# A change to a kernel

A Trainium2 kernel in raw Bass. Each change is traced through the code before it is run; then its result is given, and at the end why.

## The inputs

From the reference program:

~~~python
kernel_name = 'mk_metaformer_d2_conv_nchw512_r2_2c0a2f'
~~~

The reference program's inputs, by name, type and shape:

~~~text
x: float32 [4, 256, 32, 32]
L0_conv_norm_g: float32 [256]
L0_conv_norm_b: float32 [256]
L0_conv_in_proj_w: float32 [256, 64]
L0_conv_conv_w: float32 [128, 4]
L0_conv_conv_b: float32 [128]
L0_conv_x_proj_w: float32 [36, 128]
L0_conv_dt_proj_w: float32 [128, 4]
L0_conv_dt_proj_b: float32 [128]
L0_conv_A_log: float32 [128, 16]
L0_conv_D_param: float32 [128]
L0_conv_out_proj_w: float32 [64, 128]
L0_conv_proj_w: float32 [256, 256]
L0_conv_proj_b: float32 [256]
L0_conv_skip_scale: float32 [1]
L0_ffn_kernel: float32 [256, 256]
L0_ffn_bias: float32 [256]
L0_ffn_input_scale: float32 [1]
L0_ffn_kernel_scale: float32 [1]
L0_ffn_output_grad_scale: float32 [1]
L1_conv_gn_gamma: float32 [256]
L1_conv_gn_beta: float32 [256]
L1_conv_wq: float32 [256, 256]
L1_conv_bq: float32 [256]
L1_conv_wk: float32 [256, 256]
L1_conv_bk: float32 [256]
L1_conv_wv: float32 [256, 256]
L1_conv_bv: float32 [256]
L1_conv_wp: float32 [256, 256]
L1_conv_bp: float32 [256]
L1_ffn_gate_w: float32 [8, 256]
L1_ffn_w1: float32 [8, 1024, 256]
L1_ffn_b1: float32 [8, 1024]
L1_ffn_w2: float32 [8, 256, 1024]
L1_ffn_b2: float32 [8, 256]
~~~

## The kernel

This version passes the check below. Parts that the changes do not touch are left out, as marked.

~~~python
from contextlib import ExitStack
import concourse.bass as bass
from concourse import mybir
F32 = mybir.dt.float32
BF16 = mybir.dt.bfloat16
U32 = mybir.dt.uint32
ALU = mybir.AluOpType
ACT = mybir.ActivationFunctionType
AX_X = mybir.AxisListType.X
P = 128
B, C, L = 4, 256, 1024
CT = C // P
NH = 2
HL = L // NH
NC = 4
DM = C // NC
DI = 128
NS = 16
TAPS = 4
NI = NC * NS
NB = L // P
E = 8
HID = 1024
HB = HID // P
LNS = 5
FP8_MAX = 448.0
# ... lines 27 to 32 stand in the diff
RING = 4
R_DIF, R_CHOSEN, R_ALL = 12, 13, 40
def build_front(nc, t, x3_dram, xm_rows, logits):
    with ExitStack() as ctx:
        def sb(name, shape, dt=F32):
            return ctx.enter_context(nc.sbuf_tensor(f"{name}_sb", shape, dt))
        def sem(name):
            return ctx.enter_context(nc.semaphore(name))
        psum = ctx.enter_context(nc.psum_tensor("psum", [P, 8, 512], F32))
        ident = sb("ident", [P, P])
        mean_w = sb("mean_w", [P, P])
        group_w = sb("group_w", [P, P])
        sel = sb("sel", [P, 2 * NS, P], BF16)
        in_w = sb("in_w", [P, 2, 2 * DI])
        conv_in_w = sb("conv_in_w", [P, 2, TAPS, DI])
        xproj_dt = sb("xproj_dt", [4, DI])
        dtw = sb("dtw", [4, DI])
        dt_w = sb("dt_w", [P, DI])
        bc_w = sb("bc_w", [P, P])
        outp_w = sb("outp_w", [P, DM])
        proj_w = sb("proj_w", [P, CT, C])
        ffn_w = sb("ffn_w", [P, CT, C])
        ffn_q = sb("ffn_q", [P, CT, C], BF16)
        qk_w = sb("qk_w", [P, CT, 2 * C])
        v_w = sb("v_w", [P, CT, C])
        p_w = sb("p_w", [P, CT, C])
        gate_w = sb("gate_w", [P, CT, E])
        qk_b = sb("qk_b", [P, 2 * C])
        cols = sb("cols", [P, 24])
        NG, NBB, PB, FB, GG, GB, BV, BP_ = (cols[:, 2 * i:2 * i + 2] for i in range(8))
        dcols = sb("dcols", [P, 4])
        scal = sb("scal", [P, 8])
        alog = sb("alog", [P, NS])
        a_neg = sb("a_neg", [P, NS])
        fbias_b = sb("fbias_b", [P, CT], BF16)
        fbias = sb("fbias", [P, CT])
# ... lines 69 to 74 stand in the diff
        X = sb("X", [P, CT, L])
        X1 = sb("X1", [P, CT, L])
        X2 = sb("X2", [P, CT, L])
        T = sb("T", [P, CT, L])
        SQ = sb("SQ", [P, CT, L])
        STD = sb("STD", [P, L])
        RSTD = sb("RSTD", [P, L])
        PAD = 4
        XN = sb("XN", [P, CT, PAD + L])
        XC = sb("XC", [P, NC, L])
        SZ = sb("SZ", [P, NC, L])
        DT = sb("DT", [P, NC, L])
        DTX = sb("DTX", [P, NC, L])
        BCS = sb("BCS", [P, NC, L], BF16)
# ... lines 89 to 91 left out
        HC = sb("HC", [P, 2, L])
        YF = sb("YF", [P, L])
        YM = T
        sel_f32 = XC[:, :, :].rearrange("p c l -> p (c l)").rearrange("p (s m) -> p s m", m=P)
# ... lines 96 to 101 stand in the diff
        V = SZ[:, 0:2, :]
        CTXT = SZ[:, 2:4, :]
        XG = DT[:, 0:2, :]
        H5 = DT[:, 2:4, :]
        ATT = DTX[:, 0, 0:2 * C].rearrange("p (a d) -> p a d", a=CT)
        ATTT = DTX[:, 1, 0:2 * C].rearrange("p (a d) -> p a d", a=CT)
# ... lines 108 to 111 left out
        def halves(ap):
            return ap.rearrange("p (h n) -> p h n", h=NH)
        w_loaded = sem("w_loaded")
        prep_dve = sem("prep_dve")
        prep_act = sem("prep_act")
# ... lines 117 to 125 stand in the diff
        brep_ready = sem("brep_ready"); dbx_ready = sem("dbx_ready"); da_ready = sem("da_ready")
        h_ready = sem("h_ready"); crep_ready = sem("crep_ready"); hc_ready = sem("hc_ready"); ysum_done = sem("ysum_done")
        y_read = sem("y_read"); yf_ready = sem("yf_ready"); op_ready = sem("op_ready"); ym_done = sem("ym_done")
        pj_ready = sem("pj_ready"); x1_done = sem("x1_done")
        q_step = sem("q_step"); ff_ready = sem("ff_ready"); ff_done = sem("ff_done"); x2_done = sem("x2_done")
        g_sum_ready = sem("g_sum_ready"); g_mean_ready = sem("g_mean_ready"); g_cent = sem("g_cent")
        g_sq_ready = sem("g_sq_ready"); g_var_ready = sem("g_var_ready"); g_std_ready = sem("g_std_ready")
        g_step = sem("g_step"); xg_ready = sem("xg_ready")
        qk_ready = sem("qk_ready"); qk_done = sem("qk_done"); v_ready = sem("v_ready"); v_done = sem("v_done")
        sc_ready = sem("sc_ready"); sm_step = sem("sm_step"); sm_exp = sem("sm_exp"); att_done = sem("att_done")
        at_ready = sem("at_ready"); at_done = sem("at_done"); cx_ready = sem("cx_ready"); cx_done = sem("cx_done")
        po_ready = sem("po_ready"); xh_done = sem("xh_done"); x3_done = sem("x3_done")
        stored = sem("stored")
        tm_ready = sem("tm_ready"); tm_done = sem("tm_done"); gate_ready = sem("gate_ready"); gate_done = sem("gate_done")
        block = ctx.enter_context(nc.Block())
        loads = [
            (ident[:, :], t["c_ident"]), (mean_w[:, :], t["c_mean"]), (group_w[:, :], t["c_group"]),
            (sel_f32, t["c_sel"]), (conv_rep[:, :, :], t["conv_rep"]),
            (xproj_dt[:, :], t["xproj"][0:4, :]), (dtw[:, :], t["dtwT"]),
            (in_w[0:DM, 0, :], t["in_wT"]), (in_w[DM:P, 1, :], t["in_wT"]),
            (bc_w[:, :], t["bc_wT"]), (outp_w[:, :], t["outpT"]),
            (proj_w[:, :, :], t["projT"]), (ffn_w[:, :, :], t["ffn_k"]),
            (qk_w[:, :, 0:C], t["wqT"]), (qk_w[:, :, C:2 * C], t["wkT"]), (v_w[:, :, :], t["wvT"]),
            (p_w[:, :, :], t["wpT"]), (gate_w[:, :, :], t["gateT"]), (qk_b[:, :], t["qk_b"]),
            (cols[:, 0:16], t["cols"]), (dcols[:, 0:3], t["dcols"]), (scal[:, 0:3], t["scal"]),
# ... lines 151 to 153 left out
        @block.sync
        def _(sp):
            for dst, src in loads:
                sp.dma_start(dst, src).then_inc(w_loaded, 16)
# ... lines 158 to 164 stand in the diff
                sp.wait_ge(x1_done, b * 4)
                sp.dma_start(X[:, :, :], t["x"][b]).then_inc(x_loaded, 16)
                store(b - 1)
            store(B - 1)
            sp.wait_ge(stored, B * 32)
        @block.tensor
        def _(pe):
            def mm(o, lhsT, rhs, start, stop, **k):
                return nc.tensor.matmul(o, lhsT, rhs, start=start, stop=stop, **k)
# ... lines 174 to 191 stand in the diff
                        for c in range(CT):
                            i = mm(psum[:, bank(2 * o + h), :], w[:, c, o * P:(o + 1) * P],
                                   src[:, c, h * HL:(h + 1) * HL], c == 0, c == CT - 1)
                        i.then_inc(done, 1)
            pe.wait_ge(w_loaded, W_ALL)
            mm(psum[:, 0, 0:DI], xproj_dt[:, :], dtw[:, :], True, True).then_inc(prep_pe, 1)
            pe.wait_ge(prep_dve, PREP_DVE)
            with pe.Fori(0, B) as b:
# ... lines 200 to 234 stand in the diff
                    for h in range(NH):
                        m = mm(psum[:, h, :], sel[:, s, :], BCS[:, c, h * HL:(h + 1) * HL], True, True)
                    m.then_inc(brep_ready, 1)
                def c_rows(c, s, i, first=False):
                    if not first:
                        pe.wait_ge(hc_ready, i)
                    for h in range(NH):
                        m = mm(psum[:, 2 + h, :], sel[:, NS + s, :], BCS[:, c, h * HL:(h + 1) * HL], True, True)
                    m.then_inc(crep_ready, 1)
                def sum_states(slot, i, first, last):
                    pe.wait_ge(hc_ready, i + 1)
                    for h in range(NH):
                        m = mm(psum[:, 4 + h, :], ident[:, :], HC[:, slot, h * HL:(h + 1) * HL], first, last,
                               skip_group_check=True)
                    m.then_inc(ysum_done, 1)
                def out_proj(c):
                    pe.wait_ge(yf_ready, b * NC + c + 1)
                    if c:
                        pe.wait_ge(ym_done, b * NC + c)
# ... lines 254 to 260 left out
                for c in range(NC):
# ... lines 262 to 268 left out
                    if c:
                        pe.wait_ge(y_read, b * NC + c)
# ... lines 271 to 285 left out
                pe.wait_ge(ym_done, b * NC + NC)
# ... lines 287 to 296 left out
                mm(psum[:, 6, 0:2], group_w[:, :], g_sum, True, True).then_inc(g_mean_ready, 1)
                pe.wait_ge(g_sq_ready, b * 2 + 2)
                mm(psum[:, 7, 0:2], group_w[:, :], g_sq, True, True).then_inc(g_var_ready, 1)
                pe.wait_ge(xg_ready, b * 2 + 2)
                for n in range(NB):
                    if n >= 4:
                        pe.wait_ge(qk_done, b * NB + n - 3)
# ... lines 304 to 314 left out
                pe.wait_ge(qk_done, b * NB + NB)
                for a in range(CT):
                    for n in range(NB):
                        i = mm(psum[:, a, 0:C], QKT[:, n, a * P:(a + 1) * P], QKT[:, n, C:2 * C], n == 0, n == NB - 1)
                    i.then_inc(sc_ready, 1)
                pe.wait_ge(att_done, b * 2 + 2)
                for a in range(CT):
                    for d in range(CT):
                        i = nc.tensor.transpose(psum[:, 2, (2 * d + a) * P:(2 * d + a + 1) * P],
                                                ATT[:, a, d * P:(d + 1) * P], ident[:, :])
# ... lines 325 to 327 left out
                for a in range(CT):
                    for h in range(NH):
                        u = 2 * a + h
                        for d in range(CT):
                            i = mm(psum[:, (3 + u) % 6, :], ATTT[:, d, a * P:(a + 1) * P], V[:, d, h * HL:(h + 1) * HL],
                                   d == 0, d == CT - 1)
                        i.then_inc(cx_ready, 1)
                pe.wait_ge(cx_done, b * 4 + 4)
# ... lines 336 to 342 stand in the diff
                                                T[:, c, n * P:(n + 1) * P], ident[:, :])
                    if n % 4 == 3:
                        i.then_inc(tm_ready, 1)
                for n in range(NB):
                    for c in range(CT):
# ... lines 348 to 354 stand in the diff
            def layer_norm(k, b, eps, var_scale=1.0):
                n = (b * LNS + k) * 2
                for h in range(NH):
                    s = slice(h * HL, (h + 1) * HL)
# ... lines 359 to 370 stand in the diff
            act.wait_ge(w_loaded, W_ALL)
# ... lines 372 to 402 stand in the diff
                    def decay(s, d, free):
                        if free is not None:
                            act.wait_ge(h_ready, free)
                        nc.scalar.activation(DA[:, d, :], DT[:, c, :], ACT.Exp,
                                             scale=a_neg[:, bass.ds(s, 1)]).then_inc(da_ready, 1)
                    decay(0, 0, i - 1 if c else None)
                    decay(1, 1, i if c else None)
# ... lines 410 to 424 stand in the diff
                                         accum_out=g_sq[:, c:c + 1]).then_inc(g_sq_ready, 1)
                act.wait_ge(g_var_ready, b + 1)
                nc.scalar.activation(g_std, psum[:, 7, 0:2], ACT.Sqrt, bias=eps5[:, :]).then_inc(g_std_ready, 1)
                for u in range(4):
                    o, h = u // 2, u % 2
                    act.wait_ge(v_ready, b * 4 + u + 1)
                    nc.scalar.activation(V[:, o, h * HL:(h + 1) * HL], psum[:, 4 + u % 2, :], ACT.Identity,
                                         bias=BV[:, o:o + 1]).then_inc(v_done, 1)
                act.wait_ge(sm_step, b * 3 + 2)
                for a in range(CT):
                    nc.scalar.activation(ATT[:, a, :], psum[:, a, 0:C], ACT.Exp, scale=float(C) ** -0.5,
                                         bias=s_neg[:, a:a + 1], accum_out=s_sum[:, a:a + 1]).then_inc(sm_exp, 1)
                act.wait_ge(at_ready, b + 1)
                nc.scalar.activation(ATTT[:, :, :], psum[:, 2, :].rearrange("p (a d) -> p a d", a=CT),
                                     ACT.Copy).then_inc(at_done, 1)
                for u in range(4):
# ... lines 441 to 451 stand in the diff
            v = nc.vector
            def layer_norm(k, b, src, dst):
                n = (b * LNS + k) * 2
                for h in range(NH):
                    s = slice(h * HL, (h + 1) * HL)
                    dve.wait_ge(ln_mean, n + h + 1)
                    v.tensor_tensor(T[:, :, s], src[:, :, s],
# ... lines 459 to 469 stand in the diff
                steps[0] += 1
                i.then_inc(prep_dve, 1)
                dve.wait_ge(prep_dve, steps[0])
            def round_fp8(val, mag, dst, inv_scale, done):
                done(v.tensor_scalar(val, val, inv_scale, FP8_MAX, ALU.mult, ALU.min))
                done(v.tensor_scalar(val, val, -FP8_MAX, None, ALU.max))
                done(v.tensor_scalar(mag.bitcast(U32), val.bitcast(U32), 0x7F800000, None, ALU.bitwise_and))
                done(v.tensor_scalar(mag, mag, FP8_MIN_NORMAL, ROUND_AT, ALU.max, ALU.mult))
                done(v.tensor_tensor(val, val, mag, ALU.add))
                done(v.tensor_tensor(dst, val, mag, ALU.subtract))
            def log1p(n, e, relu, dst):
                lo, r, hi = RSTD[:, :], H[:, 0, :], H[:, 1, :]
                done = [0]
                def step(i):
                    done[0] += 1
                    i.then_inc(sp_step, 1)
                    dve.wait_ge(sp_step, n * SP_STEPS + done[0])
                step(v.scalar_tensor_tensor(lo, e, LOG_SERIES, e, ALU.is_lt, ALU.mult))
                step(v.tensor_scalar(r, lo, -1.0 / 4, None, ALU.mult))
                step(v.scalar_tensor_tensor(r, r, 1.0 / 3, lo, ALU.add, ALU.mult))
                step(v.scalar_tensor_tensor(r, r, -1.0 / 2, lo, ALU.add, ALU.mult))
                step(v.scalar_tensor_tensor(r, r, 1.0, lo, ALU.add, ALU.mult))
                dve.wait_ge(sp_ln, n + 1)
                step(v.scalar_tensor_tensor(hi, e, LOG_SERIES, STD[:, :], ALU.is_ge, ALU.mult))
                step(v.tensor_tensor(r, r, hi, ALU.add))
                v.tensor_tensor(dst, relu, r, ALU.add).then_inc(dt_done, 1)
# ... lines 496 to 501 stand in the diff
            for par in range(2):
                lo = DM * (1 - par)
                prep(v.memset(in_w[lo:lo + DM, par, :], 0.0))
            for par in range(2):
                prep(v.tensor_tensor(conv_in_w[:, par, :, :], in_w[:, par, 0:DI].unsqueeze(1).broadcast_to((P, TAPS, DI)),
                                     conv_rep[:, :, :], ALU.mult))
            dve.wait_ge(prep_pe, 1)
            prep(v.tensor_copy(dt_w[:, :], psum[:, 0, 0:DI]))
            dve.wait_ge(prep_act, 1)
            prep(v.tensor_scalar(a_neg[:, :], a_neg[:, :], -1.0, None, ALU.mult))
            prep(v.reciprocal(scal[:, 3:5], scal[:, 1:3]))
            prep(v.tensor_tensor(scal[:, 5:6], scal[:, 1:2], scal[:, 2:3], ALU.mult))
            prep(v.tensor_copy(fbias_b[:, :], FB))
            prep(v.tensor_copy(fbias[:, :], fbias_b[:, :]))
            fw = SQ[:, 0, 0:CT * C].rearrange("p (c o) -> p c o", c=CT)
            round_fp8(ffn_w[:, :, :], fw, ffn_q[:, :, :], scal[:, 4:5], prep)
            assert steps[0] == PREP_DVE
            with dve.Fori(0, B) as b:
                dve.wait_ge(x_loaded, b * 16 + 16)
# ... lines 521 to 534 stand in the diff
                    dve.wait_ge(bc_split, n * 4 + 3)
# ... lines 536 to 542 stand in the diff
                dve.wait_ge(bc_split, b * 4 * NC + 4 * NC)
                b0 = b * NI
                def drive(c, slot, i, again=True):
                    if again:
                        dve.wait_ge(h_ready, i - 1)
                    dve.wait_ge(brep_ready, i + 1)
                    v.tensor_tensor(halves(DBX[:, slot, :]), brep, halves(DTX[:, c, :]), ALU.mult).then_inc(dbx_ready, 1)
                def scan(slot, i, again=True):
# ... lines 551 to 554 left out
                    v.tensor_tensor_scan(H[:, slot, :], DA[:, slot, :], DBX[:, slot, :], 0.0, ALU.mult,
                                         ALU.add).then_inc(h_ready, 1)
                def read_out(slot, i):
                    dve.wait_ge(h_ready, i + 1)
                    dve.wait_ge(crep_ready, i + 1)
                    v.tensor_tensor(halves(HC[:, slot, :]), crep, halves(H[:, slot, :]), ALU.mult).then_inc(hc_ready, 1)
                def gate(c):
                    n = b * NC + c
# ... lines 563 to 565 left out
                    v.scalar_tensor_tensor(halves(YF[:, :]), halves(XC[:, c, :]), dcols[:, 2:3], ysum, ALU.mult,
                                           ALU.add).then_inc(y_read, 1)
                    dve.wait_ge(y_read, n + 1)
                    v.tensor_tensor(YF[:, :], YF[:, :], SZ[:, c, :], ALU.mult).then_inc(yf_ready, 1)
                def skip(c):
                    dve.wait_ge(op_ready, b * NC + c + 1)
                    p0 = DM * (c % 2)
                    v.scalar_tensor_tensor(halves(YM[p0:p0 + DM, c // 2, :]), halves(xn[p0:p0 + DM, c // 2, :]),
                                           scal[p0:p0 + DM, 0:1], psum[p0:p0 + DM, 6:8, :], ALU.mult,
                                           ALU.add).then_inc(ym_done, 1)
                drive(0, 0, b0, again=False)
                for c in range(NC):
# ... lines 578 to 595 left out
                    if c + 1 < NC:
# ... lines 597 to 602 left out
                gate(NC - 1)
                skip(NC - 1)
                dve.wait_ge(ym_done, b * NC + NC)
                layer_norm(1, b, YM, T)
                for u in range(4):
                    o, h = u // 2, u % 2
                    s = slice(h * HL, (h + 1) * HL)
                    dve.wait_ge(pj_ready, b * 4 + u + 1)
                    v.scalar_tensor_tensor(X1[:, o, s], psum[:, u, :], PB[:, o:o + 1], X[:, o, s], ALU.add,
# ... lines 612 to 618 stand in the diff
                    i.then_inc(q_step, 1)
                    dve.wait_ge(q_step, b * 6 + qs[0])
                round_fp8(T[:, :, :], SQ[:, :, :], QB, scal[:, 3:4], q_done)
                dve.wait_ge(ff_done, b * 4 + 4)
# ... lines 623 to 629 stand in the diff
                v.tensor_copy(g_mean, psum[:, 6, 0:2]).then_inc(g_step, 1)
                dve.wait_ge(g_step, b * 3 + 1)
                for c in range(CT):
                    v.tensor_scalar(XG[:, c, :], H5[:, c, :], g_mean[:, c:c + 1], None, ALU.subtract).then_inc(g_cent, 1)
                dve.wait_ge(g_std_ready, b + 1)
                v.reciprocal(g_rs, g_std).then_inc(g_step, 1)
                dve.wait_ge(g_step, b * 3 + 2)
                v.tensor_tensor(g_sc, g_rs, GG, ALU.mult).then_inc(g_step, 1)
                dve.wait_ge(g_step, b * 3 + 3)
                for c in range(CT):
                    v.tensor_scalar(XG[:, c, :], XG[:, c, :], g_sc[:, c:c + 1], GB[:, c:c + 1], ALU.mult,
                                    ALU.add).then_inc(xg_ready, 1)
                for n in range(NB):
                    dve.wait_ge(qk_ready, b * NB + n + 1)
                    v.tensor_tensor(QKT[:, n, :], psum[:, n % 4, :], qk_b[:, :], ALU.add).then_inc(qk_done, 1)
                dve.wait_ge(sc_ready, b * 2 + 2)
                v.tensor_reduce(s_max, psum[:, 0:2, 0:C], AX_X, ALU.max).then_inc(sm_step, 1)
                dve.wait_ge(sm_step, b * 3 + 1)
                v.tensor_scalar(s_neg, s_max, -(float(C) ** -0.5), None, ALU.mult).then_inc(sm_step, 1)
                dve.wait_ge(sm_exp, b * 2 + 2)
                v.reciprocal(s_rec, s_sum).then_inc(sm_step, 1)
                dve.wait_ge(sm_step, b * 3 + 3)
                for a in range(CT):
                    v.tensor_scalar(ATT[:, a, :], ATT[:, a, :], s_rec[:, a:a + 1], None, ALU.mult).then_inc(att_done, 1)
                dve.wait_ge(xh_done, b + 1)
                for u in range(4):
                    o, h = u // 2, u % 2
                    s = slice(h * HL, (h + 1) * HL)
                    dve.wait_ge(po_ready, b * 4 + u + 1)
                    v.scalar_tensor_tensor(X2[:, o, s], psum[:, u, :], BP_[:, o:o + 1], X2[:, o, s], ALU.add,
                                           ALU.add).then_inc(x3_done, 1)
# ... lines 661 to 668 stand in the diff
    import numpy as np
    f = {k: np.asarray(v) for k, v in inp.items()}
    a = {}
    def by_tile(w):
        return np.ascontiguousarray(w.reshape(w.shape[0] // P, P, w.shape[1]).transpose(1, 0, 2))
    def cols(v):
        return v.reshape(-1, P).T
    c = "L0_conv_"
    a["x"] = np.ascontiguousarray(f["x"].reshape(B, CT, P, L).transpose(0, 2, 1, 3))
    a["conv_rep"] = np.ascontiguousarray(np.broadcast_to(f[c + "conv_w"].T, (P, TAPS, DI)))
    a["xproj"] = f[c + "x_proj_w"]
    a["dtwT"] = np.ascontiguousarray(f[c + "dt_proj_w"].T)
    a["in_wT"] = np.ascontiguousarray(f[c + "in_proj_w"].T)
    a["bc_wT"] = np.ascontiguousarray(np.tile(f[c + "x_proj_w"][4:36], (4, 1)).T)
    a["outpT"] = np.ascontiguousarray(f[c + "out_proj_w"].T)
    a["projT"] = by_tile(f[c + "proj_w"].T)
# ... lines 685 to 717 left out
def build_moe(nc, t, x3_dram, xm_rows, y_rows, logits, out):
    with ExitStack() as ctx:
        def sb(name, shape, dt=F32):
            return ctx.enter_context(nc.sbuf_tensor(f"{name}_sb", shape, dt))
        def sem(name):
            return ctx.enter_context(nc.semaphore(name))
        psum = ctx.enter_context(nc.psum_tensor("psum_moe", [P, 8, 512], F32))
        ident = sb("m_ident", [P, P])
# ... lines 726 to 732 left out
        before = sb("before", [P, P])
# ... lines 734 to 762 left out
        c_loaded = sem("c_loaded"); w_loaded = sem("w_loaded"); x3_loaded = [sem(f"x3_loaded{k}") for k in range(2)]
        route = sem("route"); route_exp = sem("route_exp"); rank_ready = sem("rank_ready")
        onehot_ready = sem("onehot_ready"); onehot_used = sem("onehot_used"); onehot_hi = sem("onehot_hi"); tab_done = sem("tab_done")
        ix_ready = sem("ix_ready"); indices_there = sem("indices_there")
        xg_ready = [sem(f"xg_ready{k}") for k in range(RING)]
        t1_ready = sem("t1_ready"); xgt_done = sem("xgt_done"); m1_ready = sem("m1_ready"); hg_done = sem("hg_done")
        t2_ready = sem("t2_ready"); gelu_done = sem("gelu_done"); m2_ready = sem("m2_ready"); y_copied = sem("y_copied")
        y_stored = [sem(f"y_stored{k}") for k in range(2)]
        iy_ready = sem("iy_ready"); yg_ready = [sem(f"yg_ready{k}") for k in range(2)]
        o_half = sem("o_half"); o_ready = sem("o_ready"); ot_ready = sem("ot_ready"); o_done = sem("o_done")
        out_stored = sem("out_stored")
# ... lines 774 to 779 left out
        def _(sp):
            for d, s in consts:
                sp.dma_start(d, s).then_inc(c_loaded, 16)
            for e in range(E):
                sp.dma_start(W1[:, e, :, :], t["w1T"][e]).then_inc(w_loaded, 16)
                sp.dma_start(W2[:, e, :, :], t["w2T"][e]).then_inc(w_loaded, 16)
            rows = y_rows.rearrange("(t p) c -> t p c", p=P)
            with sp.Fori(0, NT // 2) as i:
                for k in range(2):
                    sp.wait_ge(y_copied, i * 2 + k + 1)
                    sp.dma_start(rows[i * 2 + k], YS[:, k, :]).then_inc(y_stored[k], 16)
            for k in range(2):
                sp.dma_start(X3[:, k, :, :], x3_dram[k]).then_inc(x3_loaded[k], 16)
            for b in range(B):
                sp.wait_ge(o_done, b * NB + NB)
                sp.dma_start(out[b], X3[:, b % 2, :, :]).then_inc(out_stored, 16)
                if b + 2 < B:
                    sp.wait_ge(out_stored, b * 16 + 16)
                    sp.dma_start(X3[:, b % 2, :, :], x3_dram[b + 2]).then_inc(x3_loaded[b % 2], 16)
            sp.wait_ge(out_stored, B * 16)
        @block.gpsimd
        def _(pool):
            def gather(tile, k):
                nc.gpsimd.tensor_copy(IX[:, k:k + 1], TAB[:, bass.ds(tile, 1)]).then_inc(ix_ready, 1)
                pool.wait_ge(ix_ready, tile + 1)
                pool.sem_inc(indices_there, 1)
                pool.indirect_dma_start(XG[:, k, :], None, xm_rows,
                                        bass.IndirectOffsetOnAxis(ap=IX[:, k:k + 1], axis=0)).then_inc(xg_ready[k], 16)
# ... lines 808 to 816 left out
            def gather_results(n, k):
                for j in range(2):
                    nc.gpsimd.tensor_copy(IY[:, k, j:j + 1], SLOT[:, j, bass.ds(n, 1)]).then_inc(iy_ready, 1)
                pool.wait_ge(iy_ready, n * 2 + 2)
                pool.sem_inc(indices_there, 1)
                for j, y in enumerate((Y1, Y2)):
                    pool.indirect_dma_start(y[:, k, :], None, y_rows,
                                            bass.IndirectOffsetOnAxis(ap=IY[:, k, j:j + 1], axis=0)).then_inc(yg_ready[k], 16)
# ... lines 825 to 831 left out
        def _(pe):
            def mm(o, lhsT, rhs, start, stop, **k):
                return nc.tensor.matmul(o, lhsT, rhs, start=start, stop=stop, **k)
# ... lines 835 to 838 left out
            mm(psum[:, 1, 0:NG_ * E], ones[:, :], flat, True, True).then_inc(rank_ready, 1)
# ... lines 840 to 876 left out
            pe.wait_ge(w_loaded, 2 * E * 16)
# ... lines 878 to 906 left out
        def _(act):
            act.wait_ge(c_loaded, C_ALL)
            act.wait_ge(route, R_DIF)
            nc.scalar.activation(EX[:, :], DIF[:, :], ACT.Exp).then_inc(route_exp, 1)
            act.wait_ge(route, R_ALL)
            def tile_out(tile, k, free):
                e = act.value_load(TE[0:1, bass.ds(tile, 1)], min_val=0, max_val=E - 1)
                act.wait_ge(t2_ready, tile + 1)
                for j in range(HB):
                    m = nc.scalar.activation(HGT[:, j, :], psum[:, 2 + j // 4, (j % 4) * P:(j % 4 + 1) * P], ACT.Gelu,
                                             bias=b1[:, bass.ds(e, 1), j])
# ... lines 918 to 921 left out
                nc.scalar.activation(YS[:, k, :], psum[:, 4, 0:C], ACT.Copy).then_inc(y_copied, 1)
# ... lines 923 to 928 left out
        def _(dve):
# ... lines 930 to 986 left out
            for g in range(8):
# ... lines 988 to 990 left out
                v.tensor_tensor(OLO[:, g % 2, :, :], iota_p[:, :].unsqueeze(1).broadcast_to((P, 8, P)),
                                lo[:, s].unsqueeze(2).broadcast_to((P, 8, P)), ALU.is_equal).then_inc(onehot_ready, 1)
                v.tensor_tensor(OHI[:, g % 2, :, :], iota_p[:, 0:NT].unsqueeze(1).broadcast_to((P, 8, NT)),
                                hi[:, s].unsqueeze(2).broadcast_to((P, 8, NT)), ALU.is_equal).then_inc(onehot_hi, 1)
                dve.wait_ge(onehot_hi, g + 1)
                tok = token[:, 8 * (g % 4):8 * (g % 4) + 8].unsqueeze(2).broadcast_to((P, 8, NT))
                v.tensor_tensor(OHI[:, g % 2, :, :], OHI[:, g % 2, :, :], tok, ALU.mult).then_inc(onehot_ready, 1)
            dve.wait_ge(onehot_used, 8)
            v.tensor_copy(TAB[:, :], psum[:, 2, 0:NT]).then_inc(tab_done, 1)
            def rows_turned(tile, k2):
                dve.wait_ge(t1_ready, tile + 1)
                v.tensor_copy(XGT[:, k2, :, :].rearrange("p c m -> p (c m)"), psum[:, 6, 0:C]).then_inc(xgt_done, 1)
            def hidden(tile):
                dve.wait_ge(m1_ready, tile + 1)
                v.tensor_copy(HG.rearrange("p (h n) -> p h n", h=NH), psum[:, 0:2, :]).then_inc(hg_done, 1)
# ... lines 1006 to 1016 left out
            with dve.Fori(0, B // 2) as bb:
                for b2_ in range(2):
                    for n in range(NB):
                        k = n % 2
                        g = bb * (2 * NB) + (b2_ * NB + n)
                        dve.wait_ge(yg_ready[k], bb * (2 * NB * 16) + (b2_ * NB + n - k + 2) * 16)
                        v.tensor_scalar(O[:, k, :], Y1[:, k, :], P1[:, bass.ds(g, 1)], None, ALU.mult).then_inc(o_half, 1)
                        dve.wait_ge(o_half, g + 1)
                        v.scalar_tensor_tensor(O[:, k, :], Y2[:, k, :], P2[:, bass.ds(g, 1)], O[:, k, :], ALU.mult,
                                               ALU.add).then_inc(o_ready, 1)
# ... lines 1027 to 1030 left out
                        v.tensor_tensor(x, psum[:, 5 + 2 * k, 0:C].rearrange("p (c m) -> p c m", c=CT), x,
                                        ALU.add).then_inc(o_done, 1)
def kernel(**inputs):
# ... lines 1034 to 1043 left out
    with nc.sbuf_tensor("logits_sb", [P, NG_, E], F32) as logits:
# ... lines 1045 to 1049 left out
~~~

## The check

Each version is built for the chip and then run in the instruction-level simulator with its race detector on. The run must end, and the outputs must be finite and agree with the reference within bounds. A version can fail by a data race, a semaphore race, a deadlock, NaN or inf, wrong values, a read of memory that it has not written, or a refusal by the build. The simulator fills memory that was never written with NaN and refuses most reads of bytes that still belong to an earlier tile.

## Change 1, to the kernel above

~~~diff
--- before.py
+++ after.py
@@ -27,6 +27,7 @@
 FP8_MIN_NORMAL = 2.0 ** -6
 LOG_SERIES = 1.0 / 64
 SP_STEPS = 7
+INV_POW = 1.0 / C ** 2
 ROUND_AT = 1.5 * 2.0 ** 20
 NG_ = B * NB
 NT = 2 * B * L // P + E
@@ -69,6 +70,11 @@
         eps6 = sb("eps6", [P, 1])
         eps65 = sb("eps65", [P, 1])
         eps5 = sb("eps5", [P, 1])
+        eps6_n = sb("eps6_n", [P, 1])
+        eps65_n = sb("eps65_n", [P, 1])
+        eps5_n = sb("eps5_n", [P, 1])
+        std_t = sb("std_t", [P, NB])
+        rstd_t = sb("rstd_t", [P, NB])
         small = sb("small", [P, 32])
         g_sum, g_mean, g_sq, g_std, g_rs, g_sc = (small[:, 2 * i:2 * i + 2] for i in range(6))
         s_max, s_neg, s_sum, s_rec = (small[:, 12 + 2 * i:14 + 2 * i] for i in range(4))
@@ -96,6 +102,7 @@
         conv_rep = SQ[:, 1, 0:TAPS * DI].rearrange("p (k d) -> p k d", k=TAPS)
         xn = XN[:, :, PAD:]
         R1 = YF
+        DIAG = STD
         QB = DA[:, :, :].rearrange("p a l -> p (a l)").bitcast(BF16)[:, 0:CT * L].rearrange("p (c l) -> p c l", c=CT)
         QKT = XC[:, :, :].rearrange("p c l -> p (c l)").rearrange("p (n q) -> p n q", n=NB)
         TM = XC[:, 0:2, :].rearrange("p c l -> p (c l)").rearrange("p (n q) -> p n q", n=NB)
@@ -117,9 +124,9 @@
         prep_pe = sem("prep_pe")
         x_loaded = sem("x_loaded")
         ln_mean = sem("ln_mean"); ln_cent = sem("ln_cent"); ln_sq = sem("ln_sq"); ln_var = sem("ln_var")
-        ln_std = sem("ln_std"); ln_rstd = sem("ln_rstd"); ln_done = sem("ln_done")
+        ln_std = sem("ln_std"); ln_rstd = sem("ln_rstd"); ln_diag = sem("ln_diag"); ln_rep = sem("ln_rep"); ln_done = sem("ln_done")
         aff_done = sem("aff_done")
-        inp_ready = sem("inp_ready"); silu_done = sem("silu_done")
+        xi_ready = sem("xi_ready"); xc_done = sem("xc_done"); z_ready = sem("z_ready"); sz_done = sem("sz_done")
         dtp_ready = sem("dtp_ready"); bcp_ready = sem("bcp_ready")
         sp_abs = sem("sp_abs"); sp_exp = sem("sp_exp"); sp_ln = sem("sp_ln"); sp_relu = sem("sp_relu"); sp_step = sem("sp_step")
         dt_done = sem("dt_done"); dtx_done = sem("dtx_done"); bc_split = sem("bc_split")
@@ -158,7 +165,7 @@
             def store(b):
                 sp.wait_ge(x3_done, (b + 1) * 4)
                 sp.dma_start(x3_dram[b], X2[:, :, :]).then_inc(stored, 16)
-                sp.wait_ge(tm_done, (b + 1) * 2)
+                sp.wait_ge(tm_done, (b + 1) * NB)
                 sp.dma_start(xm_rows.rearrange("(b n p) c -> b p n c", n=NB, p=P)[b], TM).then_inc(stored, 16)
             sp.dma_start(X[:, :, :], t["x"][0]).then_inc(x_loaded, 16)
             with sp.Fori(1, B) as b:
@@ -174,18 +181,27 @@
             def layer_norm(k, b, src):
                 n = (b * LNS + k) * 2
                 if k:
-                    pe.wait_ge(ln_std, n)
+                    pe.wait_ge(ln_done, (b * (LNS - 1) + k) * NH)
                 for h in range(NH):
                     s = slice(h * HL, (h + 1) * HL)
                     for c in range(CT):
                         i = mm(psum[:, 6 + h, :], mean_w[:, :], src[:, c, s], c == 0, c == CT - 1)
                     i.then_inc(ln_mean, 1)
                 for h in range(NH):
-                    s = slice(h * HL, (h + 1) * HL)
                     pe.wait_ge(ln_sq, n + h + 1)
-                    for c in range(CT):
-                        i = mm(psum[:, 6 + h, :], mean_w[:, :], SQ[:, c, s], c == 0, c == CT - 1)
+                    if h == 0:
+                        pe.wait_ge(ln_cent, n + 1)
+                    for j in range(NB // NH):
+                        m = h * (NB // NH) + j
+                        for c in range(CT):
+                            i = mm(psum[:, 6 + h, m:m + 1], SQ[:, c, m * P:(m + 1) * P], mean_w[:, 0:1],
+                                   c == 0, c == CT - 1)
                     i.then_inc(ln_var, 1)
+                if k == LNS - 1:
+                    return
+                for h in range(NH):
+                    pe.wait_ge(ln_diag, (b * (LNS - 1) + k) * NH + h + 1)
+                    mm(psum[:, 6 + h, :], mean_w[:, :], DIAG[:, h * HL:(h + 1) * HL], True, True).then_inc(ln_rep, 1)
             def linear(w, src, bank, done):
                 for o in range(CT):
                     for h in range(NH):
@@ -200,35 +216,36 @@
                 pe.wait_ge(x_loaded, b * 16 + 16)
                 layer_norm(0, b, X)
                 pe.wait_ge(aff_done, b * 4 + 2)
-                for u in range(16):
-                    c, kind, h = u // 4, (u // 2) % 2, u % 2
-                    if u >= 6:
-                        pe.wait_ge(silu_done, b * 16 + u - 5)
-                    if kind == 0:
+                def conv_proj(c):
+                    for h in range(NH):
                         for k in range(TAPS):
                             o = PAD - TAPS + 1 + k + h * HL
-                            i = mm(psum[:, u % 6, :], conv_in_w[:, c % 2, k, :], XN[:, c // 2, o:o + HL],
+                            i = mm(psum[:, 2 * (c % 2) + h, :], conv_in_w[:, c % 2, k, :], XN[:, c // 2, o:o + HL],
                                    k == 0, k == TAPS - 1)
-                    else:
-                        i = mm(psum[:, u % 6, :], in_w[:, c % 2, DI:2 * DI],
-                               XN[:, c // 2, PAD + h * HL:PAD + (h + 1) * HL], True, True)
-                    i.then_inc(inp_ready, 1)
-                pe.wait_ge(silu_done, b * 16 + 16)
+                        i.then_inc(xi_ready, 1)
+                conv_proj(0)
+                conv_proj(1)
                 for c in range(NC):
-                    if c >= 2:
-                        pe.wait_ge(sp_abs, b * NC + c - 1)
-                        pe.wait_ge(sp_relu, b * NC + c - 1)
-                    for h in range(NH):
-                        i = mm(psum[:, 2 * (c % 2) + h, :], dt_w[:, :], XC[:, c, h * HL:(h + 1) * HL], True, True)
+                    pe.wait_ge(xc_done, (b * NC + c) * NH + NH)
+                    if c:
+                        pe.wait_ge(sp_relu, b * NC + c)
+                    for h in range(NH):
+                        i = mm(psum[:, 4 + h, :], dt_w[:, :], XC[:, c, h * HL:(h + 1) * HL], True, True)
                     i.then_inc(dtp_ready, 1)
-                    if c >= 1:
+                    if c:
                         pe.wait_ge(bc_split, (b * NC + c - 1) * 4 + 2)
                     for h in range(NH):
-                        i = mm(psum[:, 4 + h, :], bc_w[:, :], XC[:, c, h * HL:(h + 1) * HL], True, True)
+                        i = mm(psum[:, 6 + h, :], bc_w[:, :], XC[:, c, h * HL:(h + 1) * HL], True, True)
                     i.then_inc(bcp_ready, 1)
+                    for h in range(NH):
+                        mm(psum[:, 2 * (c % 2) + h, :], in_w[:, c % 2, DI:2 * DI],
+                           XN[:, c // 2, PAD + h * HL:PAD + (h + 1) * HL], True, True).then_inc(z_ready, 1)
+                    if c + 2 < NC:
+                        pe.wait_ge(sz_done, (b * NC + c) * NH + NH)
+                        conv_proj(c + 2)
+                pe.wait_ge(sz_done, (b + 1) * NC * NH)
                 pe.wait_ge(bc_split, b * 4 * NC + 4 * NC)
                 pe.wait_ge(sp_relu, b * NC + NC)
-                pe.wait_ge(sp_abs, b * NC + NC)
                 def b_rows(c, s, i, first=False):
                     if not first:
                         pe.wait_ge(dbx_ready, i)
@@ -336,7 +353,6 @@
                 linear(p_w, CTXT, lambda u: u, po_ready)
                 pe.wait_ge(x3_done, b * 4 + 4)
                 layer_norm(4, b, X2)
-                pe.wait_ge(ln_done, b * 2 * LNS + 2 * LNS)
                 for n in range(NB):
                     for c in range(CT):
                         i = nc.tensor.transpose(psum[:, n // 2, (n % 2) * C + c * P:(n % 2) * C + (c + 1) * P],
@@ -348,7 +364,7 @@
                         i = mm(psum[:, 4, n * E:(n + 1) * E], T[:, c, n * P:(n + 1) * P], gate_w[:, c, :],
                                c == 0, c == CT - 1)
                 i.then_inc(gate_ready, 1)
-                pe.wait_ge(tm_done, b * 2 + 2)
+                pe.wait_ge(tm_done, b * NB + NB)
                 pe.wait_ge(gate_done, b + 1)
         @block.scalar
         def _(act):
@@ -359,12 +375,12 @@
                     act.wait_ge(ln_cent, n + h + 1)
                     nc.scalar.activation(SQ[:, :, s], T[:, :, s], ACT.Square).then_inc(ln_sq, 1)
                 for h in range(NH):
-                    s = slice(h * HL, (h + 1) * HL)
+                    m = slice(h * (NB // NH), (h + 1) * (NB // NH))
                     act.wait_ge(ln_var, n + h + 1)
-                    nc.scalar.activation(STD[:, s], psum[:, 6 + h, :], ACT.Sqrt, bias=eps[:, :],
+                    nc.scalar.activation(std_t[:, m], psum[:, 6 + h, m], ACT.Sqrt, bias=eps[:, :],
                                          scale=var_scale).then_inc(ln_std, 1)
             def affine(k, b):
-                act.wait_ge(ln_done, (b * LNS + k) * 2 + 2)
+                act.wait_ge(ln_done, (b * (LNS - 1) + k) * NH + 2)
                 for c in range(CT):
                     nc.scalar.activation(xn[:, c, :], T[:, c, :], ACT.Identity, scale=NG[:, c:c + 1],
                                          bias=NBB[:, c:c + 1]).then_inc(aff_done, 1)
@@ -372,31 +388,38 @@
             nc.scalar.activation(a_neg[:, :], alog[:, :], ACT.Exp).then_inc(prep_act, 1)
             act.wait_ge(prep_dve, PREP_DVE)
             with act.Fori(0, B) as b:
-                layer_norm(0, b, eps65, 1.0 + 1e-5)
+                layer_norm(0, b, eps65_n, (1.0 + 1e-5) * INV_POW)
                 affine(0, b)
-                for u in range(16):
-                    c, kind, h = u // 4, (u // 2) % 2, u % 2
-                    act.wait_ge(inp_ready, b * 16 + u + 1)
-                    if kind == 0:
-                        i = nc.scalar.activation(XC[:, c, h * HL:(h + 1) * HL], psum[:, u % 6, :], ACT.Silu,
-                                                 bias=dcols[:, 0:1])
-                    else:
-                        i = nc.scalar.activation(SZ[:, c, h * HL:(h + 1) * HL], psum[:, u % 6, :], ACT.Silu)
-                    i.then_inc(silu_done, 1)
+                def silu_x(c):
+                    for h in range(NH):
+                        act.wait_ge(xi_ready, (b * NC + c) * NH + h + 1)
+                        nc.scalar.activation(XC[:, c, h * HL:(h + 1) * HL], psum[:, 2 * (c % 2) + h, :], ACT.Silu,
+                                             bias=dcols[:, 0:1]).then_inc(xc_done, 1)
+                silu_x(0)
+                silu_x(1)
                 for c in range(NC):
                     n = b * NC + c
-                    tmp = T[:, c % 2, :]
+                    e = T[:, c % 2, :]
+                    act.wait_ge(bcp_ready, n + 1)
+                    nc.scalar.activation(halves(BCS[:, c, :]), psum[:, 6:8, :], ACT.Copy).then_inc(bc_split, 1)
                     act.wait_ge(dtp_ready, n + 1)
                     if c >= 2:
                         act.wait_ge(dt_done, n - 1)
-                    nc.scalar.activation(halves(tmp), psum[:, 2 * (c % 2):2 * (c % 2) + 2, :], ACT.Abs,
-                                         bias=dcols[:, 1:2]).then_inc(sp_abs, 1)
+                    nc.scalar.activation(halves(e), psum[:, 4:6, :], ACT.Abs, bias=dcols[:, 1:2]).then_inc(sp_abs, 1)
+                    nc.scalar.activation(halves(SQ[:, c % 2, :]), psum[:, 4:6, :], ACT.Relu,
+                                         bias=dcols[:, 1:2]).then_inc(sp_relu, 1)
                     act.wait_ge(sp_abs, n + 1)
-                    nc.scalar.activation(tmp, tmp, ACT.Exp, scale=-1.0).then_inc(sp_exp, 1)
+                    nc.scalar.activation(e, e, ACT.Exp, scale=-1.0).then_inc(sp_exp, 1)
                     act.wait_ge(sp_exp, n + 1)
                     if c:
                         act.wait_ge(sp_step, (n - 1) * SP_STEPS + 6)
-                    nc.scalar.activation(STD[:, :], tmp, ACT.Ln, bias=1.0).then_inc(sp_ln, 1)
+                    nc.scalar.activation(STD[:, :], e, ACT.Ln, bias=1.0).then_inc(sp_ln, 1)
+                    for h in range(NH):
+                        act.wait_ge(z_ready, n * NH + h + 1)
+                        nc.scalar.activation(SZ[:, c, h * HL:(h + 1) * HL], psum[:, 2 * (c % 2) + h, :],
+                                             ACT.Silu).then_inc(sz_done, 1)
+                    if c + 2 < NC:
+                        silu_x(c + 2)
                 for c in range(NC):
                     act.wait_ge(dt_done, b * NC + c + 1)
                     i = b * NI + c * NS
@@ -410,15 +433,15 @@
                     with act.Fori(2, NS - 1, 2) as s:
                         decay(s, 0, i + s - 1)
                         decay(s + 1, 1, i + s)
-                layer_norm(1, b, eps5)
+                layer_norm(1, b, eps5_n, INV_POW)
                 affine(1, b)
-                layer_norm(2, b, eps5)
+                layer_norm(2, b, eps5_n, INV_POW)
                 for u in range(4):
                     o, h = u // 2, u % 2
                     act.wait_ge(ff_ready, b * 4 + u + 1)
                     nc.scalar.activation(SQ[:, o, h * HL:(h + 1) * HL], psum[:, u, :], ACT.Identity,
                                          scale=scal[:, 5:6], bias=fbias[:, o:o + 1]).then_inc(ff_done, 1)
-                layer_norm(3, b, eps6)
+                layer_norm(3, b, eps6_n, INV_POW)
                 act.wait_ge(g_cent, b * 2 + 2)
                 for c in range(CT):
                     nc.scalar.activation(SQ[:, c, :], XG[:, c, :], ACT.Square,
@@ -441,11 +464,12 @@
                     act.wait_ge(cx_ready, b * 4 + u + 1)
                     nc.scalar.activation(CTXT[:, u // 2, (u % 2) * HL:(u % 2 + 1) * HL], psum[:, (3 + u) % 6, :],
                                          ACT.Copy).then_inc(cx_done, 1)
-                layer_norm(4, b, eps5)
-                for k in range(2):
-                    act.wait_ge(tm_ready, b * 2 + k + 1)
-                    nc.scalar.activation(TM[:, 4 * k:4 * k + 4, :].rearrange("p (a n) c -> p a (n c)", a=2),
-                                         psum[:, 2 * k:2 * k + 2, :], ACT.Copy).then_inc(tm_done, 1)
+                layer_norm(4, b, eps5, 1.0)
+                act.wait_ge(ln_rstd, (b + 1) * LNS * NH)
+                for n in range(NB):
+                    act.wait_ge(tm_ready, b * 2 + n // 4 + 1)
+                    nc.scalar.activation(TM[:, n, :], psum[:, n // 2, (n % 2) * C:(n % 2 + 1) * C], ACT.Identity,
+                                         scale=rstd_t[:, n:n + 1]).then_inc(tm_done, 1)
                 act.wait_ge(stored, b * 32 + 32)
         @block.vector
         def _(dve):
@@ -459,11 +483,22 @@
                                     psum[:, 6 + h, :].unsqueeze(1).broadcast_to((P, CT, HL)),
                                     ALU.subtract).then_inc(ln_cent, 1)
                 for h in range(NH):
+                    m = slice(h * (NB // NH), (h + 1) * (NB // NH))
+                    dve.wait_ge(ln_std, n + h + 1)
+                    v.reciprocal(rstd_t[:, m], std_t[:, m]).then_inc(ln_rstd, 1)
+                    if k < LNS - 1:
+                        dve.wait_ge(ln_rstd, n + h + 1)
+                        v.tensor_tensor(DIAG[:, h * HL:(h + 1) * HL].rearrange("p (n q) -> p n q", q=P),
+                                        ident[:, :].unsqueeze(1).broadcast_to((P, NB // NH, P)),
+                                        rstd_t[:, m].unsqueeze(2).broadcast_to((P, NB // NH, P)),
+                                        ALU.mult).then_inc(ln_diag, 1)
+                if k == LNS - 1:
+                    return
+                for h in range(NH):
                     s = slice(h * HL, (h + 1) * HL)
-                    dve.wait_ge(ln_std, n + h + 1)
-                    v.reciprocal(RSTD[:, s], STD[:, s]).then_inc(ln_rstd, 1)
-                    dve.wait_ge(ln_rstd, n + h + 1)
-                    v.tensor_tensor(dst[:, :, s], T[:, :, s], RSTD[:, s].unsqueeze(1).broadcast_to((P, CT, HL)),
+                    dve.wait_ge(ln_rep, (b * (LNS - 1) + k) * NH + h + 1)
+                    v.tensor_tensor(dst[:, :, s], T[:, :, s],
+                                    psum[:, 6 + h, :].unsqueeze(1).broadcast_to((P, CT, HL)),
                                     ALU.mult).then_inc(ln_done, 1)
             steps = [0]
             def prep(i):
@@ -496,6 +531,9 @@
             v.memset(eps6[:, :], 1e-6)
             v.memset(eps65[:, :], 1e-11)
             v.memset(eps5[:, :], 1e-5)
+            v.memset(eps6_n[:, :], 1e-6 * INV_POW)
+            v.memset(eps65_n[:, :], 1e-11 * INV_POW)
+            v.memset(eps5_n[:, :], 1e-5 * INV_POW)
             prep(v.memset(XN[:, :, 0:PAD], 0.0))
             dve.wait_ge(w_loaded, W_ALL)
             prep(v.tensor_copy(sel[:, :, :], sel_f32))
@@ -521,14 +559,8 @@
                 layer_norm(0, b, X, T)
                 for c in range(NC):
                     n = b * NC + c
-                    relu = SQ[:, c % 2, :]
-                    dve.wait_ge(sp_abs, n + 1)
-                    v.tensor_scalar(halves(relu), psum[:, 2 * (c % 2):2 * (c % 2) + 2, :], dcols[:, 1:2], 0.0,
-                                    ALU.add, ALU.max).then_inc(sp_relu, 1)
-                    dve.wait_ge(bcp_ready, n + 1)
-                    v.tensor_copy(halves(BCS[:, c, :]), psum[:, 4:6, :]).then_inc(bc_split, 1)
                     dve.wait_ge(bc_split, n * 4 + 1)
-                    v.tensor_tensor(halves(R1[64:128, :]), psum[64:128, 4:6, :], halves(BCS[64:128, c, :]),
+                    v.tensor_tensor(halves(R1[64:128, :]), psum[64:128, 6:8, :], halves(BCS[64:128, c, :]),
                                     ALU.subtract).then_inc(bc_split, 1)
                     dve.wait_ge(bc_split, n * 4 + 2)
                     v.tensor_copy(BCS[64:128, c, :], R1[64:128, :]).then_inc(bc_split, 1)
@@ -536,7 +568,7 @@
                     v.tensor_tensor(BCS[96:128, c, :], R1[96:128, :], BCS[96:128, c, :],
                                     ALU.subtract).then_inc(bc_split, 1)
                     dve.wait_ge(sp_exp, n + 1)
-                    log1p(n, T[:, c % 2, :], relu, DT[:, c, :])
+                    log1p(n, T[:, c % 2, :], SQ[:, c % 2, :], DT[:, c, :])
                     dve.wait_ge(dt_done, n + 1)
                     v.tensor_tensor(DTX[:, c, :], DT[:, c, :], XC[:, c, :], ALU.mult).then_inc(dtx_done, 1)
                 dve.wait_ge(dtx_done, b * NC + NC)
@@ -612,7 +644,7 @@
                                            ALU.add).then_inc(x1_done, 1)
                 dve.wait_ge(x1_done, b * 4 + 4)
                 layer_norm(2, b, X1, T)
-                dve.wait_ge(ln_done, b * 2 * LNS + 6)
+                dve.wait_ge(ln_done, b * NH * (LNS - 1) + 6)
                 qs = [0]
                 def q_done(i):
                     qs[0] += 1
@@ -623,7 +655,7 @@
                 v.tensor_tensor(X2[:, :, :], X1[:, :, :], SQ[:, :, :], ALU.add).then_inc(x2_done, 1)
                 dve.wait_ge(x2_done, b + 1)
                 layer_norm(3, b, X2, H5)
-                dve.wait_ge(ln_done, b * 2 * LNS + 8)
+                dve.wait_ge(ln_done, b * NH * (LNS - 1) + 8)
                 v.tensor_reduce(g_sum, H5, AX_X, ALU.add).then_inc(g_sum_ready, 1)
                 v.tensor_tensor(X2[:, :, :], X2[:, :, :], H5, ALU.add).then_inc(xh_done, 1)
                 dve.wait_ge(g_mean_ready, b + 1)
@@ -661,8 +693,10 @@
                 dve.wait_ge(x3_done, b * 4 + 4)
                 layer_norm(4, b, X2, T)
                 dve.wait_ge(gate_ready, b + 1)
-                v.tensor_copy(logits[:, bass.ds(b * NB, NB), :],
-                              psum[:, 4, 0:NB * E].rearrange("p (n e) -> p n e", n=NB)).then_inc(gate_done, 1)
+                dve.wait_ge(ln_rstd, (b + 1) * LNS * NH)
+                v.tensor_tensor(logits[:, bass.ds(b * NB, NB), :],
+                                psum[:, 4, 0:NB * E].rearrange("p (n e) -> p n e", n=NB),
+                                rstd_t[:, :].unsqueeze(2).broadcast_to((P, NB, E)), ALU.mult).then_inc(gate_done, 1)
                 dve.wait_ge(stored, b * 32 + 32)
 PREP_DVE = 1 + 1 + 2 + 2 + 1 + 1 + 1 + 1 + 1 + 1 + 6
 def lay_out(inp):
~~~

### Trace

Step 1. Hunks in order.
- Constant `INV_POW = 1/C**2`, which is 1/65536.
- Tiles `eps*_n`, `std_t [P,8]`, `rstd_t [P,8]`; alias `DIAG = STD`.
- Semaphores `ln_diag`, `ln_rep`, `xi_ready`, `xc_done`, `z_ready`, `sz_done` come; `inp_ready` and `silu_done` go.
- SP store waits `tm_done` at 8 per batch.
- PE layer norm: variance goes into columns of banks 6 and 7, then a replicate matmul from `DIAG`.
- PE front: conv in banks 0-3, dt in 4-5, bc in 6-7, z in banks 0-3.
- PE tail: the `ln_done` wait is dropped and `tm_done` is recounted.
- ACT: small `std_t`, a reordered softplus, Relu, the BCS copy and eight TM copies.
- DVE: reciprocal, diagonal, multiply from PSUM; relu and the BCS copy removed; logits scaled; `ln_done` recounted.

Step 2. Layer norm values. `SQ[:, c, m*P:(m+1)*P]` as stationary and `mean_w[:, 0:1]` as moving give 128 tokens by 1 in column m. With `mean_w` at 1/C, as its use implies, ACT forms sqrt((var+eps)/C²) = std/C, and the reciprocal is C/std. `DIAG[p, n, q] = ident[p,q]*rstd_t[p,n]`; the product with `mean_w` gives 1/std of token q in every row. The values are right. For k=4, scale 1.0 gives plain 1/std, applied in TM and logits per token partition.

Step 3. Do eight start flags in one bank spoil columns? The Trainium skill's PSUM page says the first matmul clears bits over the bank, not data. Each column's pair c=0, c=1 is finished before the next start, so nothing partial is lost.

Step 4. Banks 6/7 inside layer norm. PE overwrites the mean of half h after `ln_sq` n+h+1, which follows `ln_cent` n+h+1, the DVE read. ACT reads variance after `ln_var`. The replicate write waits `ln_diag`, which follows `ln_std`, so ACT has finished. DVE reads after `ln_rep`, and the next k waits `ln_done` at (4b+k)*2: for b=0 these are 2, 4, 6, 8 for k=1..4. Production is 2 for each of k=0..3, which matches. `affine(1, 0)` waits 4; `round_fp8` waits 6; `g_sum` waits 8. The counts close.

Step 5. Is `DIAG` on `STD` safe against Ln? ACT's first Ln comes after `affine`, which waits `ln_done`, after `ln_rep`, after PE's read. At k=1 DVE has already waited `sp_ln` and read `STD` itself. Later diagonals follow `ln_rep` of the previous k.

Step 6. k=4 tail. PE transposes T after `ln_sq` n+2, which implies both centrings. ACT waits `ln_rstd` (b+1)*10 before using `rstd_t`; five norms times two gives 10. DVE rewrites it in the next batch only after `stored`, which SP reaches after `tm_done` 8(b+1). The column-scaled PSUM read has one PSUM input on each engine, which is legal. `std_t` is rewritten after the `ln_rstd` wait.

Step 7. Front banks, b=0. conv(0) fills 0,1 and conv(1) fills 2,3. PE c=0 waits `xc_done` 2, so z(0) may reuse 0,1. It waits `sz_done` 2, then conv(2) takes 0,1. ACT runs silu_x(2) at the end of its c=0 trip; PE c=2 waits `xc_done` 6. At c=3, `xc_done` 8 comes from the end of ACT's c=1 trip. No cycle appears. dt(c) waits `sp_relu` 4b+c, and Abs precedes Relu on ACT, a strict FIFO queue. Relu's write of `SQ[:, c % 2, :]` follows `dt_done` n-1, the last read two chunks earlier.

Step 8. bc banks 6,7: PE c=1 waits `bc_split` 2. ACT's Copy makes 1; DVE waits 1, subtracts from PSUM and makes 2. The bank reads are therefore complete, so the bank itself is free.

Step 9. `bc_split` now has two producers. Formerly DVE made all four increments per chunk. Now ACT makes the first: `nc.scalar.activation(halves(BCS[:, c, :]), psum[:, 6:8, :], ACT.Copy).then_inc(bc_split, 1)`. Can ACT's copy for c+1 increment before DVE's third and fourth increments for c?
- For b=0, c=0: the value reaches 2 after the R1 subtract. DVE then issues `v.tensor_copy(BCS[64:128, c, :], R1[64:128, :])` and waits `n * 4 + 3` = 3.
- PE's bc(1) needs only 2, so `bcp_ready` 2 can arrive while that tensor_copy runs.
- ACT between the copies waits `dtp_ready`, `sp_abs`, `sp_exp`, `z_ready`, and `xi_ready` for chunk 2. All are produced by PE or ACT. `sp_step` is skipped at c=0. PE's conv(2) waits `sz_done`, also ACT's.
- So ACT's copy(1) may raise `bc_split` from 2 to 3, and DVE's wait for 3 can pass with its own tensor_copy incomplete.

Step 10. Does a later trip close it? At c=1 ACT waits `sp_step` (n-1)*7+6 = 6, which is log1p(0). It follows DVE's chunk 0 splits but not chunk 1's. Copy(2) therefore stays unordered with DVE's wait for 7. At c=2, `dt_done` n-1 again reaches chunk 0, and `sp_step` reaches chunk 1; copy(3) is unordered with DVE's wait for 11. After the last chunk, the next batch is ordered by the long chain. The pattern holds in three places per batch.

Step 11. Consequence. If the foreign increment meets the wait, no semaphore orders the subtract `R1[96:128] - BCS[96:128]` after the BCS write that it reads; the Vector page of the Trainium skill says the pipeline drain does not make a same-engine read-after-write safe. In usual timing PE's four-pass work and ACT's Abs, Exp, Ln and Silu make copy(1) late, so values would probably be right. The ordering is nonetheless missing, and a race detector judges that, not the margin.

Step 12. Remaining places. BCS rows of different chunks are disjoint, so copy(c+1) itself overwrites nothing of c. `b_rows` starts after `sz_done` 8(b+1), `bc_split` 16(b+1) and `sp_relu`, so banks 0-7 are free. DVE's scan part waits 16b+16, met only by the full total.

Step 13. Weighing. The arithmetic, banks and counts of the new norm close. The one fault found is the shared counter `bc_split`: ACT's next-chunk increment is unordered with DVE's waits for 4n+3. The forecast is a semaphore race report, met in the first batch at chunk 0 or 1.

Verdict before the run: it fails with a semaphore race (chance of passing: 12 in 100).

### Result

The version failed with a semaphore race.

~~~text
SemaphoreRace: Activation (I-1129) increments semaphore 128:bc_split from 4 to 5 and is not ordered after DVE (I-1575)'s wait for it >= 3, which can be met by DVE (I-1571) (incremented it to 3) and also by this update: on hardware the wait may pass after either.
~~~

## Trying a fix

Step 9 found this fault. Activation I-1129, raising `bc_split` from 4 to 5, is ACT's chunk 1 copy; DVE I-1571, making 3, is the `BCS[64:128]` copy, and DVE I-1575 is the subtract's wait for 3. ACT's chunk c copy must follow DVE's `n * 4` increments.

~~~diff
--- before.py
+++ after.py
@@ -402,4 +402,6 @@
                     e = T[:, c % 2, :]
                     act.wait_ge(bcp_ready, n + 1)
+                    if c:
+                        act.wait_ge(bc_split, n * 4)
                     nc.scalar.activation(halves(BCS[:, c, :]), psum[:, 6:8, :], ACT.Copy).then_inc(bc_split, 1)
                     act.wait_ge(dtp_ready, n + 1)
~~~

The wait puts each of ACT's increments for chunks 1 to 3 after all increments that DVE's earlier waits counted, and leaves every total at four per chunk. DVE's splits of chunk c - 1 need only ACT work already issued, including `sp_ln` for chunk c - 2, so no cycle appears. At chunk 0 the norm's chain orders the batches. The remaining risk is a second fault in the reordered softplus or norm that the first report hid. Chance of passing: 85 in 100.

The patched version passed the check.

The run confirms that the added wait removes the report and that no second fault stood behind it in the simulator; the patched version was not run on a chip. It cures the fault but over-orders: a separate counter for ACT's copies would need no such wait, and `n * 4` also holds ACT's later work until DVE's fourth increment. "DVE's `n * 4` increments" is false: DVE makes three per chunk, ACT one.

## Why change 1 failed

The rule that decides the case is the message's: a wait must not be satisfiable by an increment that is ordered neither after the wait nor after the increments that the wait counted. Before the change DVE made all four increments of a chunk in its own program order, so the next chunk's first one always came after these waits.

On a chip (not run) the wait could pass with the copy unfinished.

The trace in hindsight. The forecast before the first run was right, and step 9 decided it. Recounted, step 10's waits of 7 and 11 and ACT's `sp_step` value of 6 hold. Step 3's "eight start flags in one bank" is a miscount: `psum[:, 6 + h, m:m + 1]` puts four columns in bank 6 and four in bank 7, so each bank takes four; its conclusion is unchanged. The remark in step 11 that timing makes copy(1) late was a guess; the message agrees for this run. The result settles that the detector judges ordering and not the margin. Step 2 rested on `mean_w` holding 1/C, whose contents are not printed; the patched version's passing values agree with it.

To carry over. When one increment of a shared counter moves to another engine, check for each intermediate wait whether that engine's next-round increment is ordered after it, or after the increments that it counted; an earlier threshold that frees the next round (here 4n+2) can leave later waits (4n+3) open.
